# A change to a kernel

A Trainium2 kernel in Tile for eight cores. Each change is traced through the code before it is run; then its result is given, and at the end why.

## The inputs

From the reference program:

~~~python
kernel_name = 'mk_prb_d1_jaxref_r8_367c42'
_drawn_inputs = setup_float32
def setup_float32(seed: int=0):
    np.random.seed(seed)
    _w = jnp.asarray
    def _L0_attn_setup():
        import jax, jax.numpy as jnp
        import numpy as np
        EMBED_DIM = 128
        NUM_HEADS = 16
        D_K = EMBED_DIM // NUM_HEADS
        B, T = (4, 256)
        key = jax.random.key(0)
        k_x, k_wqkv, k_wo = jax.random.split(key, 3)
        x = jax.random.normal(k_x, (B, T, EMBED_DIM), dtype=jnp.float32)
        std = np.sqrt(2.0 / EMBED_DIM).astype(np.float32)
        W_qkv = jax.random.normal(k_wqkv, (EMBED_DIM, 3 * EMBED_DIM), dtype=jnp.float32) * std
        b_qkv = jnp.zeros((3 * EMBED_DIM,), dtype=jnp.float32)
        W_o = jax.random.normal(k_wo, (EMBED_DIM, EMBED_DIM), dtype=jnp.float32) * std
        b_o = jnp.zeros((EMBED_DIM,), dtype=jnp.float32)
        return {'x': x, 'W_qkv': W_qkv, 'b_qkv': b_qkv, 'W_o': W_o, 'b_o': b_o}
    _L0_attn_in = _L0_attn_setup()
    def _L0_ffn_setup():
        import jax, jax.numpy as jnp
        import numpy as np
        B, S, D, F, E, K = (2, 256, 128, 256, 8, 2)
        key = jax.random.key(0)
        ks = jax.random.split(key, 5)
        scale = 0.02
        return {'x': jax.random.normal(ks[0], (B, S, D), dtype=jnp.float32), 'Wg': jax.random.normal(ks[1], (E, D), dtype=jnp.float32) * scale, 'W1': jax.random.normal(ks[2], (E, F, D), dtype=jnp.float32) * scale, 'W2': jax.random.normal(ks[3], (E, F, D), dtype=jnp.float32) * scale, 'W3': jax.random.normal(ks[4], (E, D, F), dtype=jnp.float32) * scale}
    _L0_ffn_in = _L0_ffn_setup()
    _d = {'L0_attn_x': _L0_attn_in['x'], 'L0_attn_W_qkv': _L0_attn_in['W_qkv'], 'L0_attn_b_qkv': _L0_attn_in['b_qkv'], 'L0_attn_W_o': _L0_attn_in['W_o'], 'L0_attn_b_o': _L0_attn_in['b_o'], 'L0_ffn_Wg': _L0_ffn_in['Wg'], 'L0_ffn_W1': _L0_ffn_in['W1'], 'L0_ffn_W2': _L0_ffn_in['W2'], 'L0_ffn_W3': _L0_ffn_in['W3']}
    _x0 = _d['L0_attn_x']
    _d['L0_attn_x'] = jax.random.normal(jax.random.fold_in(jax.random.key(0), 1), (4, 512, 128), dtype=_x0.dtype)
    del _x0
    return _d
def setup_float32(seed=0):
    import zlib
    import numpy as np
    out = dict(_drawn_inputs(seed))
    spreads = {'L0_attn_b_qkv': (0.0, 0.1), 'L0_attn_b_o': (0.0, 0.345)}
    factors = {'L0_ffn_Wg': 8.0, 'L0_ffn_W1': 8.0, 'L0_ffn_W2': 8.0, 'L0_ffn_W3': 8.0}
    for name, (base, spread) in spreads.items():
        noise = np.random.default_rng([zlib.crc32(name.encode()), seed]).standard_normal(out[name].shape)
        drawn = base * np.exp(spread * noise) if base else spread * noise
        out[name] = jnp.asarray(drawn.astype(out[name].dtype))
    for name, factor in factors.items():
        out[name] = (out[name] * factor).astype(out[name].dtype)
    return out
def setup_inputs():
    return {k: jnp.asarray(v).astype(jnp.bfloat16) for k, v in setup_float32(0).items()}
~~~

## The kernel

This version passes the check below. Lines that stand in the diff are not repeated here, as marked.

~~~python
import ml_dtypes
import numpy as np
import concourse.bass as bass
from concourse import mybir
from concourse.kernels.custom_comms.operand import get_peer_info
from concourse.libnrt import ArmIdentity, TRN2_NUM_CORES_PER_NODE
BF = mybir.dt.bfloat16
F32 = mybir.dt.float32
I32 = mybir.dt.int32
ACT = mybir.ActivationFunctionType
ALU = mybir.AluOpType
AX = mybir.AxisListType
ENG = mybir.EngineType
T, D, H, DK, E, F = 512, 128, 16, 8, 8, 256
NEG = -1.0e30
SCALE = float(DK) ** -0.5
SUM_LO, SUM_HI = 1.0e-18, 1.0e18
N_ARMS = 4 * TRN2_NUM_CORES_PER_NODE
def input_shard_spec():
    every = ("core_a", "core_b", "hbm")
    return {
        "L0_attn_x": (("core_a", "core_b"), None, None),
        "L0_ffn_W1": (every, None, None),
        "L0_ffn_W2": (every, None, None),
        "L0_ffn_W3": (every, None, None),
    }
def _chip(arm):
    first = int(arm) // 8 * 8
    cores = [ArmIdentity(k, n=N_ARMS) for k in range(first, first + 8)]
    return [c.pa for c in sorted(cores, key=lambda c: c.logical % 8)]
# ... lines 31 to 52 stand in the diff
    x = ins["L0_attn_x"]
    wqkv, bqkv = ins["L0_attn_W_qkv"], ins["L0_attn_b_qkv"]
    wo, bo = ins["L0_attn_W_o"], ins["L0_attn_b_o"]
    wg, w1, w2, w3 = ins["L0_ffn_Wg"], ins["L0_ffn_W1"], ins["L0_ffn_W2"], ins["L0_ffn_W3"]
    out = outs[0]
    cb_np, hmx_np, tri_np = _constants()
    cb_d = nc.inline_tensor(cb_np.astype(ml_dtypes.bfloat16), name="const_cb")
    hmx_d = nc.inline_tensor(hmx_np.astype(ml_dtypes.bfloat16), name="const_hm")
    tri_d = nc.inline_tensor(tri_np.astype(ml_dtypes.bfloat16), name="const_tri")
    with (
        tc.sbuf_pool(name="sb", bufs=1) as sb,
        tc.psum_pool(name="ps", bufs=2) as ps,
        tc.psum_pool(name="ms", bufs=3) as ms,
        tc.psum_pool(name="ps1", bufs=1) as ps1,
        nc.allow_low_precision(reason="bf16 operands"),
# ... lines 68 to 99 stand in the diff
        nc.vector.memset(eps[:], 1e-5)
        ones = sb.tile([128, 128], BF, name="ones")
# ... lines 102 to 119 stand in the diff
            bank[:], lhsT=zero[:, 0:128], rhs=zero[:], start=True, stop=False, skip_group_check=True,
        )
        def after(ins, first):
            tc.add_manual_dep(
                ins.ins, first.ins.name,
                mybir.DependencyInfo(mybir.DependencyClass.NoSync, mybir.DependencyReason.DATA),
                reason="psum group order",
            )
# ... lines 128 to 211 stand in the diff
            for h in range(H):
                accumulate(
                    av[:, a, h, :], av0, P[:, j, h, 2 * a : 2 * a + 2, :].rearrange("p t i -> p (t i)"),
                    vaug[:, j, h, :],
                )
        rs = sb.tile([128, 2, H], F32, name="rs")
        at = sb.tile([128, 2, H, DK], BF, name="at")
        good = sb.tile([128, 2, H], BF, name="good")
        def normalize():
            nc.vector.reciprocal(rs[:], av[:, :, :, DK])
            nc.vector.tensor_tensor(
                at[:], av[:, :, :, 0:DK], rs[:].unsqueeze(3).to_broadcast([128, 2, H, DK]), op=ALU.mult
            )
        atT = sb.tile([128, 2, 128], BF, name="atT")
        xr = sb.tile([128, 2, D], F32, name="xr")
# ... lines 227 to 233 stand in the diff
            for a in range(2):
# ... lines 235 to 246 stand in the diff
        dm = sb.tile([128, 2], F32, name="dm")
# ... lines 248 to 279 stand in the diff
            nc.scalar.activation(e2[:], dm[:], ACT.Exp)
        def weight_steps():
            nc.vector.tensor_scalar(pr[:, :, 0], e2[:], 1.0, None, op0=ALU.add)
            nc.vector.tensor_tensor(
                pick[:], iota.unsqueeze(1).unsqueeze(1).to_broadcast([128, 2, 2, 8]),
                i8f[:].unsqueeze(3).to_broadcast([128, 2, 2, 8]), op=ALU.is_equal,
            )
            yield
            nc.vector.reciprocal(pr[:, :, 0], pr[:, :, 0])
            yield
            nc.vector.tensor_tensor(pr[:, :, 1], pr[:, :, 0], e2[:], op=ALU.mult)
            yield
            nc.vector.tensor_tensor(pick[:], pick[:], pr[:].unsqueeze(3).to_broadcast([128, 2, 2, 8]), op=ALU.mult)
            yield
            nc.vector.tensor_tensor(gate[:], pick[:, :, 0, :], pick[:, :, 1, :], op=ALU.add)
        xe = sb.tile([128, E, 2, 128], BF, name="xe")
        def gate_x(half):
            gb = ms.tile([128, 4, 2, 128], BF, name="gb", tag="ms")
# ... lines 298 to 304 stand in the diff
            )
        wt = sb.tile([128, 6, 128], BF, name="wt")
        wall = sb.tile([128, E, 6, 128], BF, name="wall")
# ... lines 308 to 410 stand in the diff
                for s in range(2):
                    nc.tensor.matmul(
                        h1[:, n, s, :], lhsT=wall[:, 4 * quad + n, s, :], rhs=xoT[:, a, :], start=True, stop=True
                    )
            return h1
        def silu(h1, lo, hi):
            sl = sb.tile([128, hi - lo, 2, 128], BF, name="sl", bufs=6)
            nc.scalar.activation(sl[:], h1[:, lo:hi], ACT.Silu)
            return sl
        def second(a, pair):
            h2 = ms.tile([128, 2, 2, 128], F32, name="h2", tag="ms")
            for n in range(2):
                for s in range(2):
                    e = 2 * pair + n
                    nc.tensor.matmul(
                        h2[:, n, s, :], lhsT=wall[:, e, 2 + s, :], rhs=xe[:, e, a, :], start=True, stop=True
                    )
            return h2
        def hidden(sl, h2):
            hid = sb.tile([128, 2, 2, 128], BF, name="hid", bufs=8)
            nc.vector.tensor_tensor(hid[:], sl, h2[:], op=ALU.mult)
            return hid
# ... lines 433 to 496 stand in the diff
        third(1, 3, hid[1, 3])
        order.__exit__(None, None, None)
        count = nc.values_load(
# ... lines 500 to 505 stand in the diff
                    qs[:].unsqueeze(1), QE[:, bass.ds(hh, 1), :, :].rearrange("p h t i -> p h (t i)")
                )
                for g in range(2):
                    rows = slice(64 * g, 64 * g + 64)
                    for a in range(2):
                        n = 2 * a + 2
                        sf = ps.tile([128, 2, 256], F32, name="sf", tag="sc")
                        nc.tensor.matmul(
                            sf[:, 0 : a + 1].rearrange("q a k -> q (a k)"),
                            lhsT=qs[rows, 128 * a : 128 * a + 128],
                            rhs=KT[g][rows, 0 : 256 * (a + 1)], start=True, stop=True,
                        )
                        sm = sb.tile([128, 2, 256], F32, name="sm", tag="sm")
                        if a:
                            nc.vector.tensor_copy(sm[:, 0, :], sf[:, 0, :])
                        nc.vector.tensor_tensor(
                            sm[:, a, :].unsqueeze(1), sf[:, a, :].unsqueeze(1),
                            tri[:, bass.ds(par, 1), :], op=ALU.add,
                        )
                        mx = sb.tile([128, 1], F32, name="mx", tag="mx")
# ... lines 526 to 540 stand in the diff
                        for j in range(n):
                            nc.tensor.matmul(
                                avf[:], lhsT=pts[:, j, :],
                                rhs=vaug[:, j, bass.ds(hh + 8 * g, 1), :].rearrange("p h d -> p (h d)"),
                                start=j == 0, stop=j == n - 1,
                            )
                        rf = sb.tile([128, 1], F32, name="rf", tag="rf")
                        nc.vector.reciprocal(rf[:], avf[:, DK : DK + 1])
                        nc.vector.tensor_scalar(
                            at[:, a, bass.ds(hh + 8 * g, 1), :].rearrange("p h d -> p (h d)"), avf[:, 0:DK], rf[:],
                            None, op0=ALU.mult,
                        )
# ... lines 553 to 559 stand in the diff
            (arrived,) = cc.sems
            for arm in tc.SwitchCoreId([ENG.Pool], n=N_ARMS):
                rank = arm.logical % 8
                cores = _chip(arm)
                if rank:
                    peer = get_peer_info(arm.pa, cores[0])
                    for a in range(2):
                        cc.remote_dma(
                            recv[:, rank // 2, a, rank % 2, :], o[:, a, :], remote_sem=arrived,
                            pid=peer.peer_pid, routing_id=peer.peer_routing_id,
                            dma_engine_mask=peer.peer_dma_mask,
                        )
                else:
                    cc.wait_entry_barrier(synchronizes=[recv[:]])
                    cc.wait_inc(arrived, 2 * sum(_engines(c, arm.pa) for c in cores[1:]), acquire=[recv[:]])
        ov = out.rearrange("b (a q p) d -> q b a p d", a=2, p=2)
        nc.sync.dma_start(out=ov[:, 0, :, 0, :], in_=o[:])
        nc.scalar.dma_start(out=ov[:, 0, :, 1, :], in_=recv[:, 0, :, 1, :])
        nc.sync.dma_start(
            out=ov[:, 1:4].rearrange("q b a p d -> q (b a) (p d)"),
            in_=recv[:, 1:4].rearrange("q b a p d -> q (b a) (p d)"),
        )
~~~

## The check

Each version is built for the chip and then run in the instruction-level simulator with its race detector on. The run must end, and the outputs must be finite and agree with the reference within bounds. A version can fail by a data race, a semaphore race, a deadlock, NaN or inf, wrong values, a read of memory that it has not written, or a refusal by the build. The simulator fills memory that was never written with NaN and refuses most reads of bytes that still belong to an earlier tile. Tile gives a tile its slot at its first write; tiles of one tag take their slots in the order in which the code first writes them, while other ready work may be reordered; a deadlock over slots is found when the kernel is built.

## Change 1, to the kernel above

~~~diff
--- before.py
+++ after.py
@@ -31,22 +31,17 @@
 def _engines(src, dst):
     return get_peer_info(src, dst).peer_dma_mask.bit_count()
 def _constants():
-    ident = np.eye(128, dtype=np.float32)
     iota = np.tile(np.arange(8, dtype=np.float32), (128, 1))
     hmx = np.zeros((128, 8, 64), np.float32)
     hmx[np.arange(128), (np.arange(128) // DK) % 8, :] = 1.0
-    c = np.arange(2)[:, None, None, None]
-    k = np.arange(64)[None, :, None, None]
-    p = np.arange(2)[None, None, :, None]
-    i = np.arange(64)[None, None, None, :]
-    keep = (2 * k + c <= 2 * i + p).astype(np.float32).reshape(128, 128)
-    q = np.arange(128)[:, None, None, None, None]
-    p = np.arange(2)[None, :, None, None, None]
-    f = np.arange(2)[None, None, :, None, None]
-    c = np.arange(2)[None, None, None, :, None]
-    k = np.arange(64)[None, None, None, None, :]
-    tri = np.where(128 * f + 2 * k + c > 2 * q + p, NEG, 0.0).astype(np.float32).reshape(128, 2, 256)
-    cb = np.concatenate([ident, keep, iota], axis=1)
+    k = np.arange(128)[:, None, None]
+    p = np.arange(2)[None, :, None]
+    i = np.arange(64)[None, None, :]
+    keep = (k <= 2 * i + p).astype(np.float32).reshape(128, 128)
+    q = np.arange(128)[:, None, None]
+    k = np.arange(256)[None, None, :]
+    tri = np.where(k > 2 * q + p, NEG, 0.0).astype(np.float32)
+    cb = np.concatenate([keep, iota], axis=1)
     return cb, hmx, tri
 def kernel(tc, ins, outs):
     nc = tc.nc
@@ -68,32 +63,39 @@
     ):
         order = tc.manual_schedule(engines={ENG.PE, ENG.DVE, ENG.Activation, ENG.Pool})
         order.__enter__()
-        x_sb = sb.tile([128, 2, 2, D], BF, name="x_sb")
-        for a in range(2):
-            nc.sync.dma_start(out=x_sb[:, a], in_=x[0, 256 * a : 256 * a + 256].rearrange("(q c) d -> q c d", c=2))
-        cbt = sb.tile([128, 264], BF, name="cbt")
-        nc.sync.dma_start(out=cbt[:], in_=cb_d[:, :])
-        ident, iota = cbt[:, 0:128], cbt[:, 256:264]
-        keep2 = cbt[:, 128:256].rearrange("k (p i) -> k p i", p=2)
+        x_sb = sb.tile([128, 4, D], BF, name="x_sb")
         wqkv_sb = sb.tile([128, 384], BF, name="wqkv_sb")
+        hmx = sb.tile([128, 8, 64], BF, name="hmx")
+        cbt = sb.tile([128, 136], BF, name="cbt")
+        xq = sb.tile([128, 2, 2, D], BF, name="xq")
+        wn = sb.tile([128, 3, 2, D], BF, name="wn")
+        wo_sb = sb.tile([128, D], BF, name="wo_sb")
+        bo_sb = sb.tile([1, D], BF, name="bo_sb")
+        tri = sb.tile([128, 2, 256], BF, name="tri")
+        nc.sync.dma_start(out=x_sb[:, 0:2], in_=x[0, 0:256].rearrange("(j p) d -> p j d", p=128))
         nc.scalar.dma_start(out=wqkv_sb[:], in_=wqkv[:, :])
-        bqv = sb.tile([128, 2], BF, name="bqv")
-        nc.gpsimd.dma_start(out=bqv[:], in_=bqkv.rearrange("(s p) -> p s", s=3)[:, 0::2])
-        hmx = sb.tile([128, 8, 64], BF, name="hmx")
-        wg_sb = sb.tile([8, D], BF, name="wg_sb")
-        nc.gpsimd.dma_start(out=wg_sb[:], in_=wg[:, :])
-        wn = sb.tile([128, 3, 2, D], BF, name="wn")
-        bo_sb = sb.tile([1, D], BF, name="bo_sb")
-        wo_sb = sb.tile([128, D], BF, name="wo_sb")
-        tri = sb.tile([128, 2, 256], BF, name="tri")
+        nc.scalar.preload_act_table_set("natural_log_exp_and_others")
+        nc.sync.dma_start(out=x_sb[:, 2:4], in_=x[0, 256:512].rearrange("(j p) d -> p j d", p=128))
+        nc.sync.dma_start(out=hmx[:], in_=hmx_d[:, :, :])
         nc.sync.dma_start(out=wn[:, 0], in_=w1[0].rearrange("(p s) d -> p s d", s=2))
         nc.sync.dma_start(out=wn[:, 1], in_=w2[0].rearrange("(p s) d -> p s d", s=2))
         nc.sync.dma_start(out=wn[:, 2].rearrange("d s f -> d (s f)"), in_=w3[0])
-        nc.sync.dma_start(out=hmx[:], in_=hmx_d[:, :, :])
+        nc.sync.dma_start(out=cbt[:], in_=cb_d[:, :])
+        nc.sync.dma_start(
+            out=xq[:].rearrange("q a c d -> q a (c d)"), in_=x[0].rearrange("(a q c) d -> q a (c d)", a=2, c=2)
+        )
         nc.sync.dma_start(out=wo_sb[:], in_=wo[:, :])
         nc.sync.dma_start(out=bo_sb[:], in_=bo[:].rearrange("(o d) -> o d", o=1))
         nc.sync.dma_start(out=tri[:], in_=tri_d[:, :, :])
-        nc.scalar.preload_act_table_set("natural_log_exp_and_others")
+        iota = cbt[:, 128:136]
+        keep2 = cbt[:, 0:128].rearrange("k (p i) -> k p i", p=2)
+        ident = sb.tile([128, 128], BF, name="ident")
+        center = sb.tile([128, 128], BF, name="center")
+        nc.vector.memset(ident[:], 0.0)
+        nc.gpsimd.affine_select(
+            out=ident[:], in_=ident[:], compare_op=ALU.not_equal, fill=1.0, base=0, pattern=[[-1, 128]],
+            channel_multiplier=1,
+        )
         zero = sb.tile([128, 512], BF, name="zero")
         nc.vector.memset(zero[:], 0.0)
         eps = sb.tile([128, 1], F32, name="eps")
@@ -102,18 +104,23 @@
         nc.vector.memset(ones[:], 1.0)
         pid = nc.vector.partition_id()
         par = nc.vector.snap(pid % 2, min_val=0, max_val=1)
+        bqv = sb.tile([128, 2], BF, name="bqv")
+        nc.gpsimd.dma_start(out=bqv[:], in_=bqkv.rearrange("(s p) -> p s", s=3)[:, 0::2])
+        wg_sb = sb.tile([8, D], BF, name="wg_sb")
+        nc.gpsimd.dma_start(out=wg_sb[:], in_=wg[:, :])
         P = sb.tile([128, 4, H, 4, 64], BF, name="P")
         vaug = sb.tile([128, 4, H, DK + 1], BF, name="vaug")
         recv = sb.tile([128, 4, 2, 2, D], BF, name="recv")
         bq = sb.tile([128, 1], F32, name="bq")
         bv = sb.tile([128, 128], BF, name="bv")
         KT = [sb.tile([128, 512], BF, name=f"KT{g}") for g in range(2)]
+        for g in range(2):
+            nc.vector.memset(KT[g][64 - 64 * g : 128 - 64 * g, :], 0.0)
+        nc.vector.tensor_scalar(center[:], ident[:], -1.0 / D, None, op0=ALU.add)
         nc.gpsimd.memset(vaug[:, :, :, DK : DK + 1], 1.0)
-        for g in range(2):
-            nc.gpsimd.memset(KT[g][64 - 64 * g : 128 - 64 * g, :], 0.0)
         nc.gpsimd.memset(P[:, 1, :, 0, :], 0.0)
+        nc.gpsimd.memset(P[:, 3, :, 2, :], 0.0)
         nc.gpsimd.tensor_copy(bq[:], bqv[:, 0:1])
-        nc.gpsimd.memset(recv[:], 0.0)
         bank = ps1.tile([128, 512], F32, name="bank")
         av = bank[:, 0:288].rearrange("p (a h d) -> p a h d", a=2, h=H)
         av0 = nc.tensor.matmul(
@@ -128,84 +135,88 @@
         def accumulate(dst, first, lhsT, rhs):
             m = nc.tensor.matmul(dst, lhsT=lhsT, rhs=rhs, start=False, stop=False, skip_group_check=True)
             after(m, first)
-        def spin(n):
+        def spin(n, w=224):
             for _ in range(n):
-                accumulate(bank[:, 288:512], av0, zero[:, 0:128], zero[:, 0:224])
-        spin(12)
+                accumulate(bank[:, 288 : 288 + w], av0, zero[:, 0:128], zero[:, 0:w])
+        spin(6)
         st = sb.tile([128, 4, 6], F32, name="st")
-        mv = sb.tile([128, 2, 2, 2], F32, name="mv")
-        lnv = sb.tile([128, 2, 2], F32, name="lnv")
-        rstd = sb.tile([128, 2, 2], F32, name="rstd")
-        xn = sb.tile([128, 2, 2, D], BF, name="xn")
-        for a in range(2):
-            for c in range(2):
-                nc.vector.bn_stats(st[:, 2 * a + c, :], x_sb[:, a, c, :])
-            for c in range(2):
-                nc.vector.bn_aggr(mv[:, a, c, :], st[:, 2 * a + c, :])
-            nc.scalar.activation(lnv[:, a, :], mv[:, a, :, 1], ACT.Ln, bias=eps[:])
-            nc.scalar.activation(rstd[:, a, :], lnv[:, a, :], ACT.Exp, scale=-0.5)
-        def apply_norm(a, c):
-            nc.vector.tensor_scalar(
-                xn[:, a, c, :], x_sb[:, a, c, :], mv[:, a, c, 0:1], rstd[:, a, c : c + 1],
-                op0=ALU.subtract, op1=ALU.mult,
-            )
-        xT = sb.tile([128, 4, 128], BF, name="xT")
+        mv = sb.tile([128, 4, 2], F32, name="mv")
+        lnv = sb.tile([128, 4], F32, name="lnv")
+        rstd = sb.tile([128, 4], F32, name="rstd")
+        rsb = sb.tile([128, 4], BF, name="rsb")
+        def stats(a):
+            two = slice(2 * a, 2 * a + 2)
+            for j in (2 * a, 2 * a + 1):
+                nc.vector.bn_stats(st[:, j, :], x_sb[:, j, :])
+            for j in (2 * a, 2 * a + 1):
+                nc.vector.bn_aggr(mv[:, j, :], st[:, j, :])
+        def inverse_std(a):
+            two = slice(2 * a, 2 * a + 2)
+            nc.scalar.activation(lnv[:, two], mv[:, two, 1], ACT.Ln, bias=eps[:])
+            for dst in (rsb, rstd):
+                nc.scalar.activation(dst[:, two], lnv[:, two], ACT.Exp, scale=-0.5)
+        rT = sb.tile([128, 4, 128], BF, name="rT")
+        xro = sb.tile([128, 2, 128], BF, name="xro")
+        rso = sb.tile([128, 2, 128], BF, name="rso")
         xoT = sb.tile([128, 2, 128], BF, name="xoT")
-        tps = [ms.tile([128, 2, 128], BF, name=f"tp{a}", tag="ms") for a in range(2)]
+        wc = sb.tile([128, 384], BF, name="wc")
+        rtp = [ms.tile([128, 2, 128], BF, name="rtp0", tag="ms"), None]
+        wcp = ms.tile([128, 384], F32, name="wcp", tag="ms")
+        rbp = [ms.tile([128, 2, 128], BF, name="rbp0", tag="ms"), None]
         qps = [ms.tile([128, 128], F32, name="q0", tag="ms"), None]
-        kps = [ms.tile([128, 256], F32, name=f"k{a}", tag="ms") for a in range(2)]
-        vps = ms.tile([128, 4, H, DK], F32, name="vps", tag="ms")
-        qps[1] = ms.tile([128, 128], F32, name="q1", tag="ms")
-        wps = ps.tile([128, 2, 8, 128], BF, name="wps", tag="sc")
-        rps = ps.tile([128, 520], BF, name="rps", tag="sc")
+        kps = [ps.tile([128, 256], F32, name="k0", tag="sc"), None]
+        rtp[1] = ps.tile([128, 2, 128], BF, name="rtp1", tag="sc")
         def flip_x(a):
-            for c in range(2):
-                nc.tensor.transpose(tps[a][:, c, :], xn[:, a, c, :], ident)
-        def keep_x(a, copy):
-            copy(
-                xT[:, 2 * a : 2 * a + 2, :].rearrange("p f (c i) -> p f c i", c=2),
-                tps[a][:].rearrange("p c (f i) -> p f c i", f=2),
-            )
+            for f in range(2):
+                nc.tensor.transpose(rtp[a][:, f, :], x_sb[:, 2 * a + f, :], ident[:])
+        def keep_x(a):
+            nc.scalar.copy(rT[:, 2 * a : 2 * a + 2, :], rtp[a][:])
+        def mine(src):
+            return src.rearrange("p f (i c) -> p f i c", c=2)[:, :, :, bass.ds(par, 1)]
         def own_x(a):
             nc.vector.tensor_copy(
-                xoT[:, a, :].rearrange("p (f i) -> p f i", f=2), xT[:, 2 * a : 2 * a + 2, bass.ds(par * 64, 64)]
-            )
+                xro[:, a, :].rearrange("p (f i) -> p f i", f=2).unsqueeze(3), mine(rT[:, 2 * a : 2 * a + 2, :])
+            )
+        def spread(a):
+            for f in range(2):
+                nc.tensor.transpose(
+                    rbp[a][:, f, :], rsb[:, 2 * a + f : 2 * a + f + 1].to_broadcast([128, 128]), ident[:]
+                )
+        def own_std(a):
+            nc.vector.tensor_copy(rso[:, a, :].rearrange("p (f i) -> p f i", f=2).unsqueeze(3), mine(rbp[a][:]))
         qT = sb.tile([128, 256], BF, name="qT")
         QE = sb.tile([128, 8, 4, 64], BF, name="QE")
         def mm_k(a):
             nc.tensor.matmul(
-                kps[a][:], lhsT=wqkv_sb[:, 128:256], rhs=xT[:, 2 * a : 2 * a + 2, :],
-                start=True, stop=True,
+                kps[a][:], lhsT=wc[:, 128:256], rhs=rT[:, 2 * a : 2 * a + 2, :], start=True, stop=True,
             )
         def mm_q(a):
-            nc.tensor.matmul(
-                qps[a][:], lhsT=wqkv_sb[:, 0:128], rhs=xoT[:, a, :], start=True, stop=True
-            )
-        def keep_k(a):
+            nc.tensor.matmul(qps[a][:], lhsT=wc[:, 0:128], rhs=xro[:, a, :], start=True, stop=True)
+        def keep_k(a, copy):
             for g in range(2):
                 rows = slice(64 * g, 64 * g + 64)
-                nc.scalar.copy(KT[g][rows, 256 * a : 256 * a + 256], kps[a][rows, :])
+                copy(KT[g][rows, 256 * a : 256 * a + 256], kps[a][rows, :])
         def keep_q(a):
-            nc.vector.tensor_scalar(
-                qT[:, 128 * a : 128 * a + 128], qps[a][:], bq[:], None, op0=ALU.add
-            )
+            q = qT[:, 128 * a : 128 * a + 128]
+            nc.vector.tensor_tensor(q, qps[a][:], rso[:, a, :], op=ALU.mult)
+            nc.vector.tensor_scalar(q, q, bq[:], SCALE, op0=ALU.add, op1=ALU.mult)
         def expand_q(t):
             nc.vector.tensor_tensor(
                 QE[:, :, t, :], qT[:, 64 * t : 64 * t + 64].unsqueeze(1).to_broadcast([128, 8, 64]), hmx[:],
                 op=ALU.mult,
             )
-        xo = sb.tile([128, 2, D], BF, name="xo")
         keep = sb.tile([128, 64], BF, name="keep")
-        own = sb.tile([128, 2, 2], F32, name="own")
         def scores(j, t):
             s = ps.tile([128, 2, 8, 64], F32, name="s", tag="sc")
             for g in range(2):
                 nc.tensor.matmul(
                     s[:, g, :, :], lhsT=KT[g][:, 128 * j : 128 * j + 128], rhs=QE[:, :, t, :], start=True, stop=True
                 )
-            nc.scalar.activation(P[:, j, :, t, :], s[:].rearrange("p g h i -> p (g h) i"), ACT.Exp, scale=SCALE)
-        def mask(j):
-            nc.vector.tensor_tensor(
+            nc.scalar.activation(
+                P[:, j, :, t, :], s[:].rearrange("p g h i -> p (g h) i"), ACT.Exp, scale=rstd[:, j : j + 1]
+            )
+        def mask(j, eng=nc.vector):
+            eng.tensor_tensor(
                 P[:, j, :, j, :], P[:, j, :, j, :], keep[:].unsqueeze(1).to_broadcast([128, H, 64]), op=ALU.mult
             )
         def attend(a, j):
@@ -227,7 +238,7 @@
         def turn():
             atp = ms.tile([128, 2, 128], BF, name="atp", tag="ms")
             for a in range(2):
-                nc.tensor.transpose(atp[:, a, :], at[:, a, :, :].rearrange("p h d -> p (h d)"), ident)
+                nc.tensor.transpose(atp[:, a, :], at[:, a, :, :].rearrange("p h d -> p (h d)"), ident[:])
             nc.vector.tensor_copy(atT[:], atp[:])
         def project():
             yo = ms.tile([128, 2, D], F32, name="yo", tag="ms")
@@ -235,12 +246,13 @@
                 nc.tensor.matmul(yo[:, a, :], lhsT=ones[0:1, :], rhs=bo_sb[:], start=True, stop=False)
                 nc.tensor.matmul(yo[:, a, :], lhsT=bv[:], rhs=wo_sb[:], start=False, stop=False)
                 nc.tensor.matmul(yo[:, a, :], lhsT=atT[:, a, :], rhs=wo_sb[:], start=False, stop=True)
-            nc.vector.tensor_tensor(xr[:], yo[:], xo[:], op=ALU.add)
-        rT = sb.tile([128, 520], BF, name="rT")
-        wgT = rT[:, 512:520]
+            nc.vector.tensor_tensor(
+                xr[:].unsqueeze(2), yo[:].unsqueeze(2), xq[:, :, bass.ds(par, 1), :], op=ALU.add
+            )
+        wgT = sb.tile([128, 8], BF, name="wgT")
+        wgc = sb.tile([128, 2, 8], BF, name="wgc")
         gate = sb.tile([128, 2, 8], BF, name="gate")
-        gsb = sb.tile([128, 3, 8], F32, name="gsb")
-        sc = sb.tile([128, 2, 8], F32, name="sc")
+        rsn = sb.tile([128, 2], F32, name="rsn")
         m8 = sb.tile([128, 2, 8], F32, name="m8")
         i8 = sb.tile([128, 2, 8], mybir.dt.uint32, name="i8")
         i8f = sb.tile([128, 2, 2], F32, name="i8f")
@@ -248,32 +260,31 @@
         e2 = sb.tile([128, 2], F32, name="e2")
         pr = sb.tile([128, 2, 2], F32, name="pr")
         pick = sb.tile([128, 2, 2, 8], F32, name="pick")
+        def gating_weights(eng):
+            wgp = ms.tile([128, 8], BF, name="wgp", tag="ms")
+            nc.tensor.transpose(wgp[:], wg_sb[:], ident[0:8, 0:8])
+            eng.tensor_copy(wgT[:], wgp[:])
+            wgf = ms.tile([128, 8], F32, name="wgf", tag="ms")
+            nc.tensor.matmul(wgf[:], lhsT=center[:], rhs=wgT[:], start=True, stop=True)
+            eng.tensor_copy(wgc[:, 0, :], wgf[:])
+            eng.tensor_tensor(wgc[:, 1, :], wgf[:], wgc[:, 0, :], op=ALU.subtract)
         def gating_scores():
-            gps = ms.tile([128, 3, 2, 8], F32, name="gps", tag="ms")
+            gps = ms.tile([128, 3, 8], F32, name="gps", tag="ms")
             for a in range(2):
-                for c in range(2):
-                    nc.tensor.matmul(gps[:, a, c, :], lhsT=rT[:, 256 * a + 128 * c : 256 * a + 128 * c + 128], rhs=wgT, start=True, stop=True)
-            nc.tensor.matmul(gps[:, 2, 0, :], lhsT=ones[:], rhs=wgT, start=True, stop=True)
+                for k in range(2):
+                    nc.tensor.matmul(gps[:, a, :], lhsT=xro[:, a, :], rhs=wgc[:, k, :], start=k == 0, stop=k == 1)
+                nc.tensor.matmul(gps[:, 2, a : a + 1], lhsT=rso[0:1, a, :], rhs=ones[0:1, 0:1], start=True, stop=True)
             return gps
         def gating_steps(gps):
-            nc.vector.tensor_copy(gsb[:, 0:2, :].unsqueeze(2), gps[:, 0:2, bass.ds(par, 1), :])
-            nc.vector.tensor_copy(gsb[:, 2, :], gps[:, 2, 0, :])
-            yield
-            nc.vector.tensor_tensor(
-                sc[:], gsb[:, 2, :].unsqueeze(1).to_broadcast([128, 2, 8]),
-                own[:, :, 0].unsqueeze(2).to_broadcast([128, 2, 8]), op=ALU.mult,
-            )
-            yield
-            nc.vector.tensor_tensor(sc[:], gsb[:, 0:2, :], sc[:], op=ALU.subtract)
-            yield
             for a in range(2):
-                nc.vector.max(m8[:, a, :], sc[:, a, :])
+                nc.vector.max(m8[:, a, :], gps[:, a, :])
+            nc.vector.tensor_copy(rsn[:], gps[:, 2, 0:2])
             yield
             nc.vector.tensor_tensor(dm[:], m8[:, :, 1], m8[:, :, 0], op=ALU.subtract)
             for a in range(2):
-                nc.vector.max_index(i8[:, a, :], m8[:, a, :], sc[:, a, :])
+                nc.vector.max_index(i8[:, a, :], m8[:, a, :], gps[:, a, :])
             yield
-            nc.vector.tensor_tensor(dm[:], dm[:], own[:, :, 1], op=ALU.mult)
+            nc.vector.tensor_tensor(dm[:], dm[:], rsn[:], op=ALU.mult)
             nc.vector.tensor_copy(i8f[:], i8[:, :, 0:2])
             yield
         def gating_exp():
@@ -298,7 +309,7 @@
             for n in range(4):
                 for a in range(2):
                     e = 4 * half + n
-                    nc.tensor.transpose(gb[:, n, a, :], gate[:, a, e : e + 1].to_broadcast([128, 128]), ident)
+                    nc.tensor.transpose(gb[:, n, a, :], gate[:, a, e : e + 1].to_broadcast([128, 128]), ident[:])
             nc.vector.tensor_tensor(
                 xe[:, 4 * half : 4 * half + 4, :, :], gb[:], xoT[:].unsqueeze(1).to_broadcast([128, 4, 2, 128]),
                 op=ALU.mult,
@@ -308,103 +319,109 @@
         def flip_w(m):
             for s in range(2):
                 blk = wn[:, m].rearrange("d s f -> d (s f)")[:, s::2] if m == 2 else wn[:, m, s, :]
-                nc.tensor.transpose(wps[:, m // 2, 2 * (m % 2) + s, :], blk, ident)
-        def flip_raw(a):
-            for c in range(2):
-                n = 256 * a + 128 * c
-                nc.tensor.transpose(rps[:, n : n + 128], x_sb[:, a, c, :], ident)
-        flip_raw(0)
-        flip_w(0)
-        flip_w(1)
-        apply_norm(0, 0)
-        apply_norm(0, 1)
+                nc.tensor.transpose(wps[:, 2 * m + s, :], blk, ident[:])
+        stats(0)
         flip_x(0)
-        apply_norm(1, 0)
-        apply_norm(1, 1)
-        nc.scalar.copy(wt[:, 0:4], wps[:, 0, 0:4])
-        flip_w(2)
-        keep_x(0, nc.vector.tensor_copy)
+        spin(1)
+        nc.tensor.matmul(wcp[:, 0:256], lhsT=center[:], rhs=wqkv_sb[:, 0:256], start=True, stop=True)
+        nc.tensor.matmul(wcp[:, 256:384], lhsT=center[:], rhs=wqkv_sb[:, 256:384], start=True, stop=True)
+        keep_x(0)
+        inverse_std(0)
+        nc.scalar.copy(wc[:], wcp[:])
+        spread(0)
+        own_x(0)
+        own_std(0)
         flip_x(1)
-        nc.scalar.copy(wt[:, 4:6], wps[:, 1, 0:2])
-        nc.vector.tensor_copy(keep[:].unsqueeze(1), keep2[:, bass.ds(par, 1), :])
-        own_x(0)
+        mm_q(0)
         mm_k(0)
-        mm_q(0)
-        keep_k(0)
-        keep_x(1, nc.vector.tensor_copy)
-        flip_raw(1)
-        nc.tensor.transpose(rps[:, 512:520], wg_sb[:], ident[0:8, 0:8])
+        keep_k(0, nc.scalar.copy)
+        keep_q(0)
+        expand_q(0)
+        expand_q(1)
+        keep_x(1)
+        wps = ms.tile([128, 6, 128], BF, name="wps", tag="ms")
+        for m in range(3):
+            flip_w(m)
+        scores(0, 0)
+        kps[1] = ms.tile([128, 256], F32, name="k1", tag="ms")
         mm_k(1)
-        keep_k(1)
-        keep_q(0)
-        nc.vector.tensor_copy(own[:, :, 0].unsqueeze(2), mv[:, :, bass.ds(par, 1), 0])
-        expand_q(0)
+        scores(1, 1)
+        stats(1)
+        inverse_std(1)
+        nc.vector.tensor_copy(wt[:], wps[:])
+        keep_k(1, nc.vector.tensor_copy)
         with tc.collective(replica_groups=[list(range(8))], shared_outs=[wall[:]], sems=1) as cc:
             (landed,) = cc.sems
             for arm in tc.SwitchCoreId([ENG.Pool], n=N_ARMS):
                 rank = arm.logical % 8
                 cores = _chip(arm)
-                for k in range(8):
-                    dst = (rank + k) % 8
-                    peer = get_peer_info(arm.pa, cores[dst])
-                    cc.remote_dma(
-                        wall[:, rank], wt[:], remote_sem=landed, pid=peer.peer_pid,
-                        routing_id=peer.peer_routing_id, dma_engine_mask=peer.peer_dma_mask,
-                    )
-                cc.wait_inc(landed, sum(_engines(c, arm.pa) for c in cores), acquire=[wall[:]])
-        nc.gpsimd.memset(P[:, 3, :, 2, :], 0.0)
+                masks = [get_peer_info(arm.pa, c).peer_dma_mask for c in cores]
+                near = min(masks)
+                moves = []
+                for same in sorted(set(masks)):
+                    to = [c for c, m in zip(cores, masks) if m == same]
+                    moves.append((same if same == near else same & ~near, to))
+                cc.remote_dma_fused([
+                    bass.RemoteDMATransfer(
+                        dma_engine_mask=engines, srcs=[wt[:]],
+                        dsts=[
+                            bass.Dst(
+                                wall[:, rank], rid=get_peer_info(arm.pa, c).peer_routing_id,
+                                pnc=get_peer_info(arm.pa, c).peer_pid, write_sem=landed.sem,
+                            ) for c in to
+                        ],
+                    ) for engines, to in moves
+                ])
+                total = sum(e.bit_count() * len(to) for e, to in moves)
+                cc.wait_inc(landed, total, acquire=[wall[:]])
         nc.gpsimd.tensor_copy(bv[:], bqv[:, 1:2].to_broadcast([128, 128]))
-        def mm_v(j):
-            nc.tensor.matmul(vps[:, j, :, :], lhsT=xT[:, j, :], rhs=wqkv_sb[:, 256:384], start=True, stop=True)
+        rbp[1] = ms.tile([128, 2, 128], BF, name="rbp1", tag="ms")
+        spread(1)
+        own_x(1)
+        own_std(1)
+        qps[1] = ms.tile([128, 128], F32, name="q1", tag="ms")
+        mm_q(1)
+        keep_q(1)
+        expand_q(2)
+        vps = ms.tile([128, 4, H, DK], F32, name="vps", tag="ms")
         for j in range(4):
-            mm_v(j)
-        spin(1)
-        scores(0, 0)
-        expand_q(1)
-        own_x(1)
-        mm_q(1)
-        scores(1, 1)
-        nc.vector.tensor_copy(rT[:], rps[:])
+            nc.tensor.matmul(vps[:, j, :, :], lhsT=rT[:, j, :], rhs=wc[:, 256:384], start=True, stop=True)
+        scores(0, 1)
+        gating_weights(nc.vector)
         gps = gating_scores()
-        keep_q(1)
-        nc.vector.tensor_copy(own[:, :, 1].unsqueeze(2), rstd[:, :, bass.ds(par, 1)])
-        expand_q(2)
+        scores(2, 2)
+        expand_q(3)
         steps = gating_steps(gps)
         next(steps)
-        scores(0, 1)
-        spin(2)
-        expand_q(3)
+        nc.vector.tensor_tensor(
+            vaug[:, :, :, 0:DK], vps[:], rstd[:].unsqueeze(2).unsqueeze(3).to_broadcast([128, 4, H, DK]), op=ALU.mult
+        )
         next(steps)
-        nc.vector.tensor_copy(vaug[:, :, :, 0:DK], vps[:])
+        nc.vector.tensor_copy(keep[:].unsqueeze(1), keep2[:, bass.ds(par, 1), :])
         next(steps)
-        scores(2, 2)
-        spin(2)
-        nc.vector.tensor_copy(xo[:].unsqueeze(2), x_sb[:, :, bass.ds(par, 1), :])
-        next(steps)
+        xc = ms.tile([128, 256], F32, name="xc", tag="ms")
+        nc.tensor.matmul(xc[:], lhsT=center[:], rhs=xro[:].rearrange("p a i -> p (a i)"), start=True, stop=True)
+        nc.vector.tensor_tensor(
+            xoT[:].rearrange("p a i -> p (a i)"), xc[:], rso[:].rearrange("p a i -> p (a i)"), op=ALU.mult
+        )
+        gating_exp()
+        scores(3, 3)
         mask(0)
-        next(steps)
-        next(steps)
-        scores(3, 3)
-        gating_exp()
+        scores(0, 2)
+        for _ in weight_steps():
+            pass
         mask(1)
         attend(0, 0)
-        scores(0, 2)
-        attend(0, 1)
-        steps = weight_steps()
-        mask(2)
-        next(steps)
-        next(steps)
-        scores(0, 3)
-        next(steps)
-        mask(3)
-        for _ in steps:
-            pass
-        spin(2)
         scores(1, 2)
         gate_x(0)
+        attend(0, 1)
+        scores(0, 3)
+        gate_x(1)
         scores(1, 3)
-        gate_x(1)
-        attend(1, 3)
+        mask(2)
+        mask(3)
+        scores(2, 3)
+        nc.scalar.preload_act_table_set("silu_and_others")
         def first(a, quad):
             h1 = ps.tile([128, 4, 2, 128], F32, name="h1", tag="sc")
             for n in range(4):
@@ -433,64 +450,69 @@
         def third(a, pair, hid):
             for n in range(2):
                 for s in range(2):
-                    accumulate(acc[:, a, :], acc0, hid[:, n, s, :], wall[:, 2 * pair + n, 4 + s, :])
+                    accumulate(accs[a], starts[a], hid[:, n, s, :], wall[:, 2 * pair + n, 4 + s, :])
         kept = {}
         def keep_second(a, pair):
             h2 = second(a, pair)
             kept[a, pair] = sb.tile([128, 2, 2, 128], BF, name=f"h2_{a}{pair}")
             nc.vector.tensor_copy(kept[a, pair][:], h2[:])
+        sl, hid, h2, h1 = {}, {}, {}, {}
         keep_second(0, 0)
-        scores(2, 3)
-        nc.scalar.preload_act_table_set("silu_and_others")
         attend(1, 0)
         keep_second(0, 1)
+        attend(1, 3)
+        h1[0, 0] = first(0, 0)
+        keep_second(0, 2)
+        sl[0, 0] = silu(h1[0, 0], 0, 4)
+        h1[0, 1] = first(0, 1)
+        sl[0, 1] = silu(h1[0, 1], 0, 4)
         attend(1, 1)
-        keep_second(0, 2)
-        h00 = first(0, 0)
         attend(1, 2)
-        h01 = first(0, 1)
-        keep_second(0, 3)
         normalize()
         nc.vector.tensor_scalar(good[:], av[:, :, :, DK], SUM_LO, None, op0=ALU.is_ge)
+        nc.vector.scalar_tensor_tensor(good[:], av[:, :, :, DK], SUM_HI, good[:], op0=ALU.is_le, op1=ALU.mult)
         cnt = sb.tile([1, 1], I32, name="cnt")
         cntf = sb.tile([1, 1], F32, name="cntf")
-        sl, hid = {}, {}
-        sl[0, 0] = silu(h00, 0, 4)
+        keep_second(0, 3)
+        keep_second(1, 0)
         turn()
-        nc.vector.scalar_tensor_tensor(good[:], av[:, :, :, DK], SUM_HI, good[:], op0=ALU.is_le, op1=ALU.mult)
+        h1[1, 0] = first(1, 0)
+        sl[1, 0] = silu(h1[1, 0], 0, 4)
         cps = ms.tile([1, 32], F32, name="cps", tag="ms")
         nc.tensor.matmul(cps[:], lhsT=ones[:, 0:1], rhs=good[:].rearrange("p a h -> p (a h)"), start=True, stop=True)
+        accs = [bank[:, 0:128], None]
+        starts = [
+            nc.tensor.matmul(
+                accs[0], lhsT=zero[:, 0:128], rhs=zero[:, 0:128], start=True, stop=False, skip_group_check=True
+            ),
+            None,
+        ]
         hid[0, 0] = hidden(sl[0, 0][:, 0:2], kept[0, 0])
         hid[0, 1] = hidden(sl[0, 0][:, 2:4], kept[0, 1])
-        h10 = first(1, 0)
-        sl[0, 1] = silu(h01, 0, 4)
         nc.vector.tensor_reduce(cntf[:], cps[:], axis=AX.X, op=ALU.add)
-        acc = ms.tile([128, 2, D], F32, name="acc", tag="ms")
-        acc0 = nc.tensor.matmul(
-            acc[:].rearrange("p a d -> p (a d)"), lhsT=zero[:, 0:128], rhs=zero[:, 0:256],
-            start=True, stop=False, skip_group_check=True,
-        )
-        keep_second(1, 0)
+        third(0, 0, hid[0, 0])
+        third(0, 1, hid[0, 1])
+        keep_second(1, 1)
+        h1[1, 1] = first(1, 1)
         nc.vector.tensor_copy(cnt[:], cntf[:])
-        third(0, 0, hid[0, 0])
-        h11 = first(1, 1)
-        third(0, 1, hid[0, 1])
         hid[0, 2] = hidden(sl[0, 1][:, 0:2], kept[0, 2])
         hid[0, 3] = hidden(sl[0, 1][:, 2:4], kept[0, 3])
-        sl[1, 0] = silu(h10, 0, 4)
+        sla = silu(h1[1, 1], 0, 2)
+        slb = silu(h1[1, 1], 2, 4)
         project()
-        h2 = {}
-        h2[1, 1] = second(1, 1)
         third(0, 2, hid[0, 2])
         third(0, 3, hid[0, 3])
+        acc1 = ms.tile([128, D], F32, name="acc", tag="ms")
+        accs[1] = acc1[:]
+        starts[1] = nc.tensor.matmul(
+            accs[1], lhsT=zero[:, 0:128], rhs=zero[:, 0:128], start=True, stop=False, skip_group_check=True
+        )
         h2[1, 2] = second(1, 2)
+        h2[1, 3] = second(1, 3)
         hid[1, 0] = hidden(sl[1, 0][:, 0:2], kept[1, 0])
-        hid[1, 1] = hidden(sl[1, 0][:, 2:4], h2[1, 1])
+        hid[1, 1] = hidden(sl[1, 0][:, 2:4], kept[1, 1])
         third(1, 0, hid[1, 0])
-        h2[1, 3] = second(1, 3)
         third(1, 1, hid[1, 1])
-        sla = silu(h11, 0, 2)
-        slb = silu(h11, 2, 4)
         hid[1, 2] = hidden(sla[:], h2[1, 2])
         third(1, 2, hid[1, 2])
         hid[1, 3] = hidden(slb[:], h2[1, 3])
@@ -500,6 +522,11 @@
             cnt[0:1, 0:1], min_val=0, max_val=4096,
         )
         with tc.If(count < 2 * H * 128):
+            rba = ps.tile([128, 4, 128], BF, name="rba", tag="sc")
+            for j in range(4):
+                nc.tensor.transpose(rba[:, j, :], rsb[:, j : j + 1].to_broadcast([128, 128]), ident[:])
+            for g in range(2):
+                nc.vector.tensor_tensor(KT[g][:], KT[g][:], rba[:].rearrange("p j k -> p (j k)"), op=ALU.mult)
             with tc.For_i(0, 8, 1) as hh:
                 qs = sb.tile([128, 256], BF, name="qs")
                 nc.vector.tensor_copy(
@@ -526,15 +553,15 @@
                         nc.vector.tensor_reduce(
                             mx[:], sm[:, 0 : a + 1, :].rearrange("q a k -> q (a k)"), axis=AX.X, op=ALU.max
                         )
-                        nc.vector.tensor_scalar(mx[:], mx[:], -SCALE, None, op0=ALU.mult)
+                        nc.vector.tensor_scalar(mx[:], mx[:], -1.0, None, op0=ALU.mult)
                         pf = sb.tile([128, 512], BF, name="pf", tag="pf")
                         nc.scalar.activation(
                             pf[:, 0 : 256 * (a + 1)],
-                            sm[:, 0 : a + 1, :].rearrange("q a k -> q (a k)"), ACT.Exp, scale=SCALE, bias=mx[:],
+                            sm[:, 0 : a + 1, :].rearrange("q a k -> q (a k)"), ACT.Exp, bias=mx[:],
                         )
                         pt = ps.tile([128, 4, 128], BF, name="pt", tag="sc")
                         for j in range(n):
-                            nc.tensor.transpose(pt[:, j, :], pf[:, 128 * j : 128 * j + 128], ident)
+                            nc.tensor.transpose(pt[:, j, :], pf[:, 128 * j : 128 * j + 128], ident[:])
                         pts = sb.tile([128, 4, 128], BF, name="pts", tag="pts")
                         nc.vector.tensor_copy(pts[:, 0:n, :], pt[:, 0:n, :])
                         avf = ps.tile([128, DK + 1], F32, name="avf", tag="sc")
@@ -553,7 +580,8 @@
             turn()
             project()
         o = sb.tile([128, 2, D], BF, name="o")
-        nc.vector.tensor_tensor(o[:], acc[:], xr[:], op=ALU.add)
+        for a in range(2):
+            nc.vector.tensor_tensor(o[:, a, :], accs[a], xr[:, a, :], op=ALU.add)
         with tc.collective(
             replica_groups=[list(range(8))], shared_outs=[recv[:]], sems=1
         ) as cc:
~~~

### Trace

1. Diff in order.
   - `_constants`: `ident` leaves `cb` (now 136 columns); `keep` and `tri` take natural key order.
   - Loads: `x_sb` as four 128-token blocks, new `xq`; `ident` by memset and `affine_select`, new `center`.
   - Memsets: `KT` moves to Vector, `P[:, 3, :, 2, :]` moves up, `nc.gpsimd.memset(recv[:], 0.0)` goes.
   - Norm: folded into `wc`, `rstd`, `rso`, `rsb`; new tiles in tags `ms` and `sc`.
   - Gating: `wgc` high and low parts, `gps` read directly.
   - First collective: `remote_dma_fused`, new `total`.
   - Schedule reordered; accumulators become `bank[:, 0:128]` and `acc1`.
   - Fallback: `rba` scales `KT`; the scale moves into q.
   - `o`: two adds.

2. Constants and token order. `rT[:, j, k]` holds token 128j+k. `mine` takes token 128f+2i+par inside half a, so query block t=2a+f covers tokens 128t to 128t+127. On the diagonal, `k <= 2 * i + p` is causal; blocks j<t need no mask. The calls are (0,0), (1,1), (0,1), (2,2), (3,3), (0,2), (1,2), (0,3), (1,3), (2,3): all ten. `attend(0,1)` also reads `P[:, 1, :, 0, :]`, and `attend(1,3)` reads `P[:, 3, :, 2, :]`; both are zeroed. In `tri`, q=64f+i gives token 2q+p within the half. The order agrees.

3. Is `ident` ready and `center` exact? Vector writes zero, Pool fills where p-j is 0, and Vector then adds -1/128. Tile orders the accesses to these tiles. 127/128 and -1/128 are exact in bf16. The matrix is symmetric, so `lhsT=center` subtracts the column mean.

4. Does the algebra survive? `wc` is the centred weight; k is raw until `scale=rstd[:, j : j + 1]`, one value per key partition. q is `qps*rso`, then plus `bq`, times SCALE. `vaug` is `vps*rstd`. `xoT` is `xc*rso`, the normalized own rows. Gating ranks centred unnormalized scores, a positive factor apart, and `dm` is multiplied by `rsn`. The fallback multiplies `KT` by `rba`. No factor is applied twice.

5. Operands. `keep_q`, `wgc[:, 1, :]`, `xc` and both `o` adds each have one PSUM tensor input, as the Trainium skill's PSUM page requires. Pool touches SBUF only. `mine(rbp[a][:])` reads bf16 from PSUM at an element-aligned start, also legal. Transposes write bf16 tiles with even unit-step runs.

6. PSUM space. `bank` takes one bank, `sc` two slots of 4096 bytes (four banks), and `ms` three banks: `vps` and `h2` are 2048 bytes, `wps` 1536. The sum is eight.

7. Can the slots deadlock? First `ms` trips: `rtp0`, `wcp`, `rbp0` fill three slots; `keep_x(0)`, the `wc` copy and `own_std(0)` precede `q0`. Middle: `vps` lives while `wgp`, `wgf` and `gps` pass, and in the code `max_index` ends `gps` before `xc`. Last: `acc1`, `h2[1,2]`, `h2[1,3]` make three; the hidden products release two, leaving room for `atp` and `yo` in the fallback. In `sc`, `rtp1` and `k0` are released before `scores(0, 0)` and `scores(1, 1)`; `h1[1,0]` follows `silu` of `h1[0,0]`. No cycle appears.

8. Does `starts[0]` damage `av`? It overwrites columns 0 to 127 and clears the bank's bits. `normalize` and both `good` instructions are coded before it, and read dependencies hold it back. No `attend` or `spin` follows. The zero write sets the bits of its own columns, so `third` adds. The fallback uses `avf`. Inside `gps`, each two-matmul group ends before another `start=True`, so its sum is kept.

9. First collective. For each of eight senders, `wall[:, rank]` is written on every core, including itself. Groups share a mask; groups other than `near` use `same & ~near`. `total` counts outgoing increments, whereas the old code counted incoming ones as `_engines(c, arm.pa)`. What goes out equals what arrives if each peer sends to this core on as many engines as this core sends to it. The mask values are not printed and the Trainium skill does not say, so no fault follows from them. `acquire=[wall[:]]` orders the readers.

10. Removed block: who writes `recv` now? Rank 0's slices are `recv[:, rank // 2, a, rank % 2, :]`: rank 1 gives (0,1), rank 4 gives (2,0), rank 7 gives (3,1). Rank 0 waits on `arrived` before reading, and its unfilled (0,0) slice is not read because `o` is stored there. On rank 0 every read byte has a writer.

11. On ranks 1 to 7, every `remote_dma` is sent to `cores[0]`, so nothing arrives in their own `recv`. The final two loads from it are outside the rank switch:
    `nc.scalar.dma_start(out=ov[:, 0, :, 1, :], in_=recv[:, 0, :, 1, :])` and the store of `recv[:, 1:4]`. Both run on every core. The old memset alone gave those bytes a value there. `shared_outs=[recv[:]]` names the buffer but prints no local fill.

12. Could a harmless earlier value be there? `recv` is a `bufs=1` tile with its own name, and no instruction on ranks 1 to 7 writes it. Those seven cores read unwritten bytes, NaN in the simulator, and store them to `out`. The passing code stored zeros in those places, so values on those cores evidently were not compared to the reference; that does not remove the unwritten read itself, which the check lists as a failure.

13. Remaining uses: `cbt`, `hmx`, `wn`, `xq`, `tri`, `wg_sb` and `bqv` each have one load before their readers. `wps` and `rbp[1]` are assigned before the calls that use them. These places hold.

14. Weighing. The unordered fused counts remain only a possibility. The read of `recv` on seven cores occurs on every schedule. Its one uncertainty is whether cores other than rank 0 are held to the rule. The forecast is a read of never-written memory at the closing stores, with NaN as its visible content.

Verdict before the run: it reads memory that it has not written, or goes out of bounds (chance of passing: 42 in 100).

### Result

The version read memory that it had not written, or went out of bounds.

~~~text
concourse.bass_interp.WorkerFailure: Worker process crashed during simulation: 6 (exit code 1), 7 (exit code 1)
Worker 6 raised RuntimeError: Attempt to read data for sbuf tensor recv_150 (id: 24) accessed memory that's uninitialized
(The other workers' errors are in this exception's `raised`, and on stderr.)
~~~

## Trying a fix

Steps 11 and 12 found this fault. `recv_150` (id 24) in the message is the tile `recv`, and workers 6 and 7 are two of the seven cores that receive nothing. The repair restores the removed `nc.gpsimd.memset(recv[:], 0.0)`, which covers every closing store.

~~~diff
--- before.py
+++ after.py
@@ -122,4 +122,5 @@
         nc.gpsimd.memset(P[:, 3, :, 2, :], 0.0)
         nc.gpsimd.tensor_copy(bq[:], bqv[:, 0:1])
+        nc.gpsimd.memset(recv[:], 0.0)
         bank = ps1.tile([128, 512], F32, name="bank")
         av = bank[:, 0:288].rearrange("p (a h d) -> p a h d", a=2, h=H)
~~~

Every core now writes all of `recv` before the final stores, as in the passing kernel. No tile or bank is added. Workers 6 and 7 reached a read of `recv`, so the build succeeded. What remains open is the new `total` of the fused sends, a race behind it, or a value out of bounds hidden by the early stop. Chance of passing: 82 in 100.

The patched version passed the check.

The pass confirms that the restored memset cures the unwritten read; the patched version was not run on a chip. It gives up one line of the change, a Pool memset of all of `recv`. The forecast says "Workers 6 and 7 reached a read of `recv`", and the cause counts both among the cores that receive nothing. The message shows this for worker 6; worker 7's own error is not printed.

## Why change 1 failed

The rule is the checker's, stated with the check: no read of memory that the version has not written. Before the change the memset gave every byte a value.

Zeros on ranks 1 to 7 are not results. On a chip, without the memset, the two stores would put stale SBUF bytes into those cores' `out`, where the passing kernel puts zeros; rank 0's `out` is filled from remotely written `recv` or from `o`. Not run on a chip.

The trace in hindsight. The forecast was right, and steps 10 to 12 decided it. The message settles the doubt in step 14: cores other than rank 0 are held to the rule. Step 9 left the equality of outgoing and incoming counts to mask values that are not printed; the patched version leaves that collective alone and passes, so it was no fault under the check. The slot trips of step 7 also held. Step 13 gives `wn` one load, where it has three, one for each slice. Steps 12 and 14 expected NaN to be stored or seen, where the simulator refused the read itself. Neither detail touches the verdict.

To carry over. When a change removes a buffer's initial memset, list for each core, not only the receiving rank, who writes the bytes before that core reads them, with the reads outside the rank switch included.
